# A change to a kernel

A Trainium2 kernel in raw Bass. Each change is traced through the code before it is run; then its result is given, and at the end why.

## The inputs

The reference program's inputs, by name, type and shape:

~~~text
x: float32 [16, 128, 256]
ctx_1024: float32 [16, 128, 256]
L0_attn_in_proj_w: float32 [5, 256, 640]
L0_attn_conv_w: float32 [5, 512, 4]
L0_attn_conv_b: float32 [5, 512]
L0_attn_out_proj_w: float32 [5, 512, 256]
L0_attn_ssm_ln_g: float32 [5, 256]
L0_attn_ssm_ln_b: float32 [5, 256]
L0_attn_wq: float32 [256, 1024]
L0_attn_wk: float32 [256, 1024]
L0_attn_wv: float32 [256, 1024]
L0_attn_wo: float32 [1024, 256]
L0_attn_attn_ln_g: float32 [256]
L0_attn_attn_ln_b: float32 [256]
L0_xattn_W_q: float32 [256, 256]
L0_xattn_b_q: float32 [256]
L0_xattn_W_k: float32 [256, 256]
L0_xattn_b_k: float32 [256]
L0_xattn_W_v: float32 [256, 256]
L0_xattn_b_v: float32 [256]
L0_xattn_W_o: float32 [256, 256]
L0_xattn_b_o: float32 [256]
L0_ffn_router_kernel_DE: float32 [256, 8]
L0_ffn_kernel_gating_EDF: float32 [8, 256, 512]
L0_ffn_kernel_up_EDF: float32 [8, 256, 512]
L0_ffn_kernel_down_EFD: float32 [8, 512, 256]
L1_attn_Wq: float32 [256, 256]
L1_attn_Wk: float32 [256, 256]
L1_attn_Wv: float32 [256, 256]
L1_xattn_inv_scale_factor: float32 [1, 1]
L1_xattn_ln1_w: float32 [256]
L1_xattn_ln1_b: float32 [256]
L1_xattn_ln2_w: float32 [256]
L1_xattn_ln2_b: float32 [256]
L1_xattn_ln3_w: float32 [256]
L1_xattn_ln3_b: float32 [256]
L1_xattn_ln4_w: float32 [256]
L1_xattn_ln4_b: float32 [256]
L1_ffn_rhs: float32 [256, 256]
~~~

## The kernel

This version passes the check below. Parts that the changes do not touch are left out, as marked.

~~~python
from contextlib import ExitStack
import concourse.bass as bass
from concourse import mybir
F32 = mybir.dt.float32
F32R = mybir.dt.float32r
BF16 = mybir.dt.bfloat16
I32 = mybir.dt.int32
U32 = mybir.dt.uint32
ALU = mybir.AluOpType
ACT = mybir.ActivationFunctionType
AX = mybir.AxisListType
P = 128
SEQS = 16
# ... lines 14 to 31 left out
def first_norms(nc, io, mem):
# ... lines 33 to 94 left out
    def turn(pe, h):
# ... lines 96 to 98 left out
        for s in range(2):
            for k in range(KD):
                col = k * D + s * P
                tr = pe.transpose(psum[6 + h % 2][:, col:col + P],
# ... lines 103 to 106 left out
def split_w_in(pool, mem, layer, part, in_use=None):
# ... lines 108 to 116 left out
def keep_at_work(pe, mem, bank, products):
    ident = mem["ident"]
    for _ in range(products):
        pe.matmul(mem["psum"][bank][:, 0:P], ident[:, :], ident[:, :], start=True, stop=True)
def stage_ssm(nc, ctx, io, mem):
# ... lines 122 to 176 left out
    with nc.Block() as block:
# ... lines 178 to 199 left out
        def _(pe):
# ... lines 201 to 286 left out
            keep_at_work(pe, mem, 0, 28)
            for h in range(2):
                start["turn"](pe, h)
            keep_at_work(pe, mem, 0, 12)
# ... lines 291 to 306 left out
            keep_at_work(pe, mem, 1, 20)
# ... lines 308 to 316 left out
            keep_at_work(pe, mem, 1, 4)
        @block.scalar
        def _(act):
# ... lines 320 to 339 left out
            def silu(layer, g, chunks, first=False):
                n = layer * GROUPS + g
                for c in chunks:
# ... lines 343 to 345 left out
                    act.activation(u_hi[:, g % 2, c, :], conv[:, c, :], ACT.Silu)
                    act.activation(conv[:, c, :], conv[:, c, :], ACT.Silu).then_inc(u_ready, 1)
# ... lines 348 to 369 left out
            act.activation(uw[:, 0, 0:1], mem["neg_one"][:, 0:1], ACT.Silu)
# ... lines 371 to 636 left out
def stage_self_attention(nc, ctx, io, mem):
# ... lines 638 to 677 left out
    S, JOB, PT = psum[0:2], psum[2:4], psum[4:6]
# ... lines 679 to 693 left out
    def tensor(pe, following):
# ... lines 695 to 714 left out
        for m in range(LAST_TICK + 1):
# ... lines 716 to 740 left out
            if 0 <= t < TICKS and t % 2 == 1:
# ... lines 742 to 758 left out
                if m == TICKS:
                    pe.wait_ge(masked, TICKS)
                    keep_at_work(pe, mem, 0, 8)
# ... lines 762 to 773 left out
    def scalar(act, following):
# ... lines 775 to 783 left out
        for m in range(LAST_TICK + 1):
            if m < TICKS:
                act.wait_ge(max_ready, m + 1)
                for i in range(4):
                    e = act.activation(prob[:, m % 4, i, :], prob[:, m % 4, i, :], ACT.Exp,
# ... lines 789 to 806 left out
    def vector(dve, following):
# ... lines 808 to 821 left out
        for m in range(LAST_TICK + 1):
# ... lines 823 to 832 left out
            if 0 <= t < TICKS:
                dve.wait_ge(exp_ready, t + 1)
                dve.reciprocal(inv[:, t % 4, :], total[:, t % 4, :]).then_inc(inv_ready, 1)
# ... lines 836 to 904 left out
EXPERTS = 8
FFN = 512
# ... lines 907 to 959 left out
def stage_cross_attention(nc, low, high, io, mem, attention, cross_handles):
# ... lines 961 to 1014 left out
    S, PT_BANK = psum[0:4], psum[4:6]
# ... lines 1016 to 1064 left out
    def gpsimd(pool, steps):
# ... lines 1066 to 1092 left out
        for phase, n, r in steps:
            at = slice(n * PAIR, (n + 1) * PAIR)
            wide = lambda t: t.unsqueeze(2).broadcast_to([P, PAIR, D])
# ... lines 1096 to 1101 left out
            elif phase == "norm":
                if n > 0:
                    pool.wait_ge(tr_ready, n)
                pool.tensor_tensor(z[:, :, :], X[:, at, :], wide(mv[:, at, 0]), ALU.subtract).then_inc(centred, 1)
                pool.wait_ge(centred, n + 1)
                pool.wait_ge(rstd_ready, n + 1)
                pool.tensor_tensor(z[:, :, :], z[:, :, :], wide(rstd[:, at]), ALU.mult).then_inc(z_ready, 1)
# ... lines 1109 to 1122 left out
    def vector(dve, steps):
# ... lines 1124 to 1133 left out
        for phase, n, r in steps:
# ... lines 1135 to 1204 left out
            elif phase == "invert_sums":
                dve.wait_ge(exp_ready[r], n + 1)
                dve.reciprocal(inv[:, n % 2, r, :], total[:, n % 2, r, :]).then_inc(inv_ready[r], 1)
# ... lines 1208 to 1217 left out
    def scalar(act, steps):
        for phase, n, r in steps:
            if phase == "exps":
# ... lines 1221 to 1223 left out
                for i in range(4):
                    e = act.activation(prob[:, n % 2, r, i, :], S[r][:, i * P:(i + 1) * P], ACT.Exp,
# ... lines 1226 to 1240 left out
    def tensor(pe, steps):
        for phase, n, r in steps:
# ... lines 1243 to 1282 left out
            elif phase == "turn_next":
# ... lines 1284 to 1291 left out
                if n == PAIRS - 1:
                    keep_at_work(pe, mem, 3, 3)
            elif phase == "logits":
                if n == 0:
                    pe.wait_ge(router_loaded, 16)
                pe.wait_ge(next_copied, n + 1)
                for s in range(PAIR):
                    for k in range(KD):
                        mm = pe.matmul(psum[6][:, s * EXPERTS:(s + 1) * EXPERTS], next_t[:, k, s * P:(s + 1) * P],
                                       router[:, k * EXPERTS:(k + 1) * EXPERTS], start=(k == 0), stop=(k == KD - 1))
                mm.then_inc(logits_ready, 1)
                if n == PAIRS - 1:
                    keep_at_work(pe, mem, 3, 18)
            elif phase == "scores":
                G, s = divmod(n, PAIR)
                pe.wait_ge(k_copied, G + 1)
                pe.wait_ge(q_copied, G + 1)
                if n >= 1:
                    for done in exp_ready:
                        pe.wait_ge(done, n)
                else:
                    pe.wait_ge(attention["masked"], 4 * SEQS)
                    pe.wait_ge(q_copied, EARLY)
                for c in range(KD):
                    for r in range(TILES):
                        rows = slice(r * ROWT, (r + 1) * ROWT)
                        mm = pe.matmul(S[r][:, c * 2 * P:(c + 1) * 2 * P], q_t[rows, G % 2, c, s * P:(s + 1) * P],
                                       k_t[rows, G % 2, :, c, s * P:(s + 1) * P], start=True, stop=True,
                                       tile_position=(r * ROWT, 0))
                        if c == KD - 1:
                            mm.then_inc(s_ready[r], 1)
                if n == 0:
                    pe.wait_ge(attention["y_added"], 2 * SEQS - 1)
                    keep_at_work(pe, mem, 6, 20)
            elif phase == "turn_probs":
                pe.wait_ge(prob_ready[r], n + 1)
                copied = n * PAIR + r // 2
                if copied > 0:
                    pe.wait_ge(pt_copied[r % 2], copied)
                else:
                    pe.wait_ge(attention[("pt_dve", "pt_act")[r % 2]], 2 * SEQS)
                for i in range(4):
                    tr = pe.transpose(PT_BANK[r % 2][:, i * P:(i + 1) * P], prob[:, n % 2, r, i, :], ident[:, :])
                tr.then_inc(pt_ready[r], 1)
                if n == SEQS - 1 and r == 2:
                    keep_at_work(pe, mem, 3, 4)
            elif phase == "outputs":
                G, s = divmod(n, PAIR)
                pe.wait_ge(v_copied, G + 1)
                if n >= 1:
                    pe.wait_ge(y_added, n)
                else:
                    pe.wait_ge(attention["y_added"], 2 * SEQS)
                for copied in pt_copied:
                    pe.wait_ge(copied, 2 * n + 2)
                for i in range(4):
                    c, par = divmod(i, 2)
                    for r in range(TILES):
                        rows = slice(r * ROWT, (r + 1) * ROWT)
                        mm = pe.matmul(OT[rows, c * P:(c + 1) * P],
                                       v[:, G % 2, par, s, c * P + r * ROWT:c * P + (r + 1) * ROWT], prob_t[:, n % 2, r, i, :],
                                       start=(par == 0), stop=(par == 1), tile_position=(0, r * ROWT))
                mm.then_inc(ot_ready, 1)
            elif phase == "project_o":
                if n == 0:
                    pe.wait_ge(w_loaded[3], 16)
                pe.wait_ge(o_ready, n + 1)
                for k in range(KD):
# ... lines 1360 to 1366 stand in the diff
        "vector": ("selections", "measure", "copy_k", "copy_q", "copy_v", "maxima", "invert_sums", "copy_probs", "copy_out", "add", "rank", "measure_next", "norm_next", "copy_next", "copy_logits"),
        "gpsimd": ("invert", "norm", "share_out", "add_bias", "invert_next")}
    steps = {"tensor": tensor, "scalar": scalar, "vector": vector, "gpsimd": gpsimd}
    def following(engine):
        def then(eng, m):
            steps[engine](eng, early_turns(m, phases[engine]))
            if m in LEAD:
                steps[engine](eng, turns(phases[engine], LEAD[m - 1] if m - 1 in LEAD else -1, LEAD[m]))
        return then
    def rest(engine, eng):
        steps[engine](eng, turns(phases[engine], LEAD[max(LEAD)], float("inf")))
    return {"sync": sync, "following": following, "rest": rest, "logits_copied": logits_copied, "z_stored": z_stored,
            "x_stored": x_stored, "spares_stored": spares_stored, "consts": consts, "handles": cross_handles}
def stage_experts(nc, ctx, io, mem, cross):
    X, ident, psum = mem["x"], mem["ident"], mem["psum"]
    sb = lambda name, shape, dt=F32: ctx.enter_context(nc.sbuf_tensor("e_" + name, shape, dt))
    sem = lambda name: mem["sems"]("e_" + name)
    W = mem["expert_raw"]
    z_rows, x_rows, share_rows = mem["z_rows"], mem["x_rows"], mem["share_rows"]
    kept = mem["kept"]
    table = lambda name: sb(name, [P, SEQS, EXPERTS])
    logit, iota = kept["logit"], kept["iota"]
    left, cand = table("left"), table("cand")
    hots = sb("hots", [P, CHOICES, SEQS, EXPERTS])
    first_hot, second_hot = hots[:, 0, :, :], hots[:, 1, :, :]
    col = {name: sb(name, [P, SEQS]) for name in ("l1", "l2", "sum", "p1", "p2", "at1", "at2", "below", "e2", "e", "gap", "w1", "w2")}
    less, prob, spot = table("less"), table("prob"), table("spot")
    picked = sb("picked", [P, CHOICES, SEQS, EXPERTS])
    share = sb("share", [P, SEQS, EXPERTS])
    either, earlier, ones_bf, before_e, fills = (kept[x] for x in ("either", "earlier", "ones_bf", "before_e", "fills"))
    over, tiles = sb("over", [P, EXPERTS, SEQS]), sb("tiles", [P, EXPERTS])
    carried, base = sb("carried", [P, EXPERTS, EXPERTS]), sb("base", [P, EXPERTS])
    pos, pos_int = sb("pos", [P, CHOICES * SEQS]), sb("pos_int", [P, CHOICES * SEQS], U32)
    lane_int, in_tile = sb("lane_int", [P, CHOICES * SEQS], U32), sb("in_tile", [P, CHOICES * SEQS])
    lane, lane_no, spare, tile_start, seq_no = (kept[x] for x in ("lane", "lane_no", "spare", "tile_start", "seq_no"))
    lane_hot = mem["l_store"][:, :].bitcast(BF16).rearrange("p (n t) -> p n t", t=P)
    token = sb("token", [P, CHOICES * SEQS, 3, SLOT_TILES + 1], BF16)
    reached = token[:, :, 2, :]
    summed = sb("summed", [P, 3, SLOT_TILES + 1])
    numbered, spared = sb("numbered", [P, SLOT_TILES + 1]), sb("spared", [P, SLOT_TILES + 1])
    index = sb("index", [P, SLOT_TILES], U32)
    share_at = sb("share_at", [P, SLOT_TILES], U32)
    passed, expert_of = sb("passed", [P, SLOT_TILES, EXPERTS - 1]), sb("expert_of", [P, SLOT_TILES])
    weights_at = sb("weights_at", [P, SLOT_TILES], I32)
    rows = sb("rows", [P, 3, D])
    rows_hi, rows_lo = kept["rows_hi"], mem["rows_lo"]
    w_hi, w_lo = mem["wide_w"]
    gate, h = sb("gate", [P, 2, FFN]), sb("h", [P, 2, FFN])
    h_t = sb("h_t", [P, 2, KF, P])
    y = sb("y", [P, 3, D])
    weight = sb("weight", [P, SLOT_TILES])
    context, cv, ck_t, rows4, gains = mem["cv"], mem["cv"], mem["ck_t"], mem["rows4"], mem["gains"]
    c_stats, c_mv, c_rstd, c_shift = sb("c_stats", [P, SEQS, 6]), sb("c_mv", [P, SEQS, 2]), sb("c_rstd", [P, SEQS]), sb("c_shift", [P, SEQS])
    cn = kept["next_z"]
    wf, wfq, diag, wt = mem["wf"], sb("wfq", [P, KD, D], BF16), picked[:, :, :, :].rearrange("p c b e -> p c (b e)"), mem["wt"]
    wq, wk = (mem["l_w"][:, i, :].rearrange("p (k n) -> p k n", k=KD) for i in range(2))
    ones = kept["ones"]
    qk_ready, wtr_ready, scales_ready, prepared = (sem(n) for n in ("qk_ready", "wtr_ready", "scales_ready", "prepared"))
    factor, inv_factor = sb("factor", [P, 1]), sb("inv_factor", [P, 1])
    w_amax, w_scale, w_inv = (sb(n, [P, KD]) for n in ("w_amax", "w_scale", "w_inv"))
    c_loaded = [sem(f"c_loaded{G}") for G in range(GROUPS)]
    c_measured, c_var_ready, c_rstd_ready, c_shift_ready = sem("c_measured"), sem("c_var_ready"), sem("c_rstd_ready"), sem("c_shift_ready")
    cn_ready, ct_ready, ck_copied, cv_ready = sem("cn_ready"), sem("ct_ready"), sem("ck_copied"), sem("cv_ready")
    l_loaded, p_loaded, w_step = sem("l_loaded"), sem("p_loaded"), sem("w_step")
    consts, z_stored, x_stored, spares_stored = cross["consts"], cross["z_stored"], cross["x_stored"], cross["spares_stored"]
    share_ready, share_stored, share_at_ready, weighed = sem("share_ready"), sem("share_stored"), sem("share_at_ready"), [sem(f"weighed{i}") for i in range(3)]
    route_step, route_exp, route_done = sem("route_step"), sem("route_exp"), sem("route_done")
# ... lines 1434 to 1456 left out
    def then(dve, op):
        count[0] += 1
        op.then_inc(route_step, 1)
        dve.wait_ge(route_step, count[0])
    def rank(dve, i, seqs):
        shape = [P, seqs.stop - seqs.start, EXPERTS]
        wide = lambda name: col[name][:, seqs].unsqueeze(2).broadcast_to(shape)
        values, value, at, hot = (logit, "l1", "at1", first_hot) if i <= RANKED else (left, "l2", "at2", second_hot)
        stage = i if i <= RANKED else i - RANKED - 1
        if stage == 0:
            then(dve, dve.tensor_reduce(col[value][:, seqs], values[:, seqs, :], AX.X, ALU.max))
        elif stage == 1:
            then(dve, dve.tensor_tensor(cand[:, seqs, :], values[:, seqs, :], wide(value), ALU.is_equal))
        elif stage == 2:
            then(dve, dve.scalar_tensor_tensor(out=cand[:, seqs, :], in0=cand[:, seqs, :], scalar=-float(EXPERTS),
                                               in1=iota[:, seqs, :], op0=ALU.mult, op1=ALU.add))
        elif stage == 3:
            then(dve, dve.tensor_reduce(col[at][:, seqs], cand[:, seqs, :], AX.X, ALU.min))
        elif stage == 4:
            then(dve, dve.tensor_tensor(hot[:, seqs, :], cand[:, seqs, :], wide(at), ALU.is_equal))
        else:
            then(dve, dve.scalar_tensor_tensor(out=left[:, seqs, :], in0=first_hot[:, seqs, :], scalar=-1e30,
                                               in1=logit[:, seqs, :], op0=ALU.mult, op1=ALU.add))
    mem["rank"], mem["rank_consts"] = rank, CONSTS
    h_on_act = lambda t: 1 <= t <= SEQS // 2 or (turns_context(t) and t % 2 == 0)
    def offset(engine, t):
        return engine.value_load(weights_at[0:1, t:t + 1], min_val=0, max_val=(EXPERTS - 1) * EXPERT_COLS)
    def turned_h(t):
        return HT[t % 2][:, :].rearrange("p (f t) -> p f t", f=KF)
    def sync(sp):
        sp.wait_ge(share_ready, 1)
        sp.dma_start(share_rows[0:SEQS * P * EXPERTS].rearrange("(b t e) a -> t b (e a)", t=P, e=EXPERTS),
                     share[:, :, :]).then_inc(share_stored, 16)
        sp.wait_ge(rank_ready, 1)
        for G in range(GROUPS):
            sp.dma_start(context[:, G * GS:(G + 1) * GS, :], io["ctx_1024"][G * GS:(G + 1) * GS].rearrange(
                "b t d -> t b d")).then_inc(c_loaded[G], 16)
        sp.dma_start(gains[:, :, :], io["qk_gains_laid"]).then_inc(p_loaded, 16)
        sp.dma_start(factor[:, :], io["L1_xattn_inv_scale_factor"].broadcast_to([P, 1])).then_inc(p_loaded, 16)
        for i, name in enumerate(("ln3_w", "ln3_b", "ln4_w", "ln4_b")):
            sp.dma_start(rows4[:, i, :], io["L1_xattn_" + name].unsqueeze(0).broadcast_to([P, D])).then_inc(p_loaded, 16)
        sp.wait_ge(sum_ready, 1)
        for i, name in enumerate(("Wq", "Wk", "Wv")):
            sp.dma_start(mem["l_w"][:, i, :], io["L1_attn_" + name + "_laid"]).then_inc(l_loaded, 16)
        sp.dma_start(wf[:, :, :], io["rhs_laid"]).then_inc(l_loaded, 16)
        last = SLOT_TILES - 1
        sp.wait_ge(y_sent[last % 3], 16 * (last // 3) + 16)
        for G in range(PAIRS_EARLY):
            mem["load_pair"](sp, G)
    def gpsimd(pool):
        def fetch_rows(t):
            if t >= 3:
                pool.wait_ge(zt_ready, t - 2)
            pool.indirect_dma_start(out=rows[:, t % 3, :], out_offset=None, in_=z_rows,
                                    in_offset=bass.IndirectOffsetOnAxis(ap=index[:, t:t + 1], axis=0)).then_inc(gathered[t % 3], 16)
        def fetch_weight(t):
            if t == 0:
                pool.wait_ge(share_at_ready, 1)
                pool.wait_ge(share_stored, 16)
            pool.indirect_dma_start(out=weight[:, t:t + 1], out_offset=None, in_=share_rows,
                                    in_offset=bass.IndirectOffsetOnAxis(ap=share_at[:, t:t + 1], axis=0)).then_inc(weighed[t % 3], 16)
        def add_rows(t):
            pool.wait_ge(y_copied, t + 1)
            if t >= 1:
                pool.wait_ge(y_sent[(t - 1) % 3], 16 * ((t - 1) // 3) + 16)
            else:
                pool.wait_ge(x_stored, 16 * PAIRS)
            pool.indirect_dma_start(out=x_rows, out_offset=bass.IndirectOffsetOnAxis(ap=index[:, t:t + 1], axis=0),
                                    in_=y[:, t % 3, :], in_offset=None, compute_op=ALU.add).then_inc(y_sent[t % 3], 16)
        pool.wait_ge(z_stored, 16 * PAIRS)
        pool.wait_ge(spares_stored, 48)
        pool.wait_ge(index_ready, 1)
        for t in range(SLOT_TILES + 3):
            if t < SLOT_TILES:
                fetch_rows(t)
            if 2 <= t < SLOT_TILES + 2:
                fetch_weight(t - 2)
            if t >= 3:
                add_rows(t - 3)
            if 6 <= t < 14:
                for handle in cross["handles"][t - 6::8]:
                    pool.sem_clear(handle)
            if t == 11:
                pool.wait_ge(c_var_ready, 1)
                pool.tensor_tensor(c_rstd[:, :], c_rstd[:, :], mem["neghalf"][:, :], ALU.pow).then_inc(c_rstd_ready, 1)
    def tensor(pe):
        pe.wait_ge(consts, CONSTS)
        pe.wait_ge(either_ready, 1)
        pe.matmul(RANK, earlier[:, :], either[:, :, :].rearrange("p b e -> p (b e)"), start=True, stop=False,
                  skip_group_check=True)
        for b in range(SEQS):
            mm = pe.matmul(RANK[:, (b + 1) * EXPERTS:], ones_bf[:, :],
# ... lines 1549 to 1555 stand in the diff
            pe.wait_ge(hot_ready, i // HOTS_AT_ONCE + 1)
            pe.wait_ge(token_seq, i // CHOICES + 1)
            mm = pe.matmul(SUM, lane_hot[:, n, :], token[:, n, :, :].rearrange("p a t -> p (a t)"),
                           start=(i == 0), stop=(i == CHOICES * SEQS - 1))
        mm.then_inc(sum_ready, 1)
        keep_at_work(pe, mem, 3, 26)
        def turn_rows(t):
            pe.wait_ge(gathered[t % 3], 16 * (t // 3) + 16)
            if t >= 1:
                pe.wait_ge(rows_split, t)
            if turns_context(t - 1):
                pe.wait_ge(ck_copied, (t - C_TURN) * KD)
            if turns_context(t):
                pe.wait_ge(cn_ready, t - C_TURN + 1)
                for k in range(KD):
                    tr = pe.transpose(CT[:, k * P:(k + 1) * P], cn[:, t % 2, k * P:(k + 1) * P], ident[:, :])
                tr.then_inc(ct_ready, 1)
            for k in range(KD):
                tr = pe.transpose(ZT[:, k * P:(k + 1) * P], rows[:, t % 3, k * P:(k + 1) * P], ident[:, :])
            tr.then_inc(zt_ready, 1)
        def widen(t, i, bank, ready):
            for k in range(KD):
                pe.wait_ge(w_split[i], t * KD + k + 1)
                mm = product(pe, bank[:, :], [x[:, t % 2, k, :] for x in (rows_hi, rows_lo)],
                             [x[:, i, k, :] for x in (w_hi, w_lo)], k == 0, k == KD - 1)
            mm.then_inc(ready, 1)
        def turn_h(t):
            pe.wait_ge(h_ready, t + 1)
            if t >= 2:
                pe.wait_ge(ht_copied, t - 1)
            for f in range(KF):
                tr = pe.transpose(HT[t % 2][:, f * P:(f + 1) * P], h[:, t % 2, f * P:(f + 1) * P], ident[:, :])
            tr.then_inc(ht_ready, 1)
        def down(t, at):
            pe.wait_ge(ht_copied, t + 1)
            if t >= 1:
                pe.wait_ge(y_copied, t)
            for f in range(KF):
                mm = pe.matmul(Y, h_t[:, t % 2, f, :], W[:, bass.ds(at + (DOWN_AT + f * D), D)],
                               start=(f == 0), stop=(f == KF - 1))
            mm.then_inc(down_ready, 1)
        pe.wait_ge(weights_at_ready, 1)
        ahead = offset(pe, 0)
# ... lines 1599 to 1604 stand in the diff
                pe.wait_ge(rows_split, t + 1)
                if t >= 2:
                    pe.wait_ge(silu_ready, t - 1)
                widen(t, 0, GATE[t % 2], gate_ready)
            if t >= 1:
                turn_h(t - 1)
            if t < SLOT_TILES:
                if t >= 2:
                    pe.wait_ge(h_ready, t - 1)
                widen(t, 1, UP[t % 2], up_ready)
            if t + 1 < SLOT_TILES:
                turn_rows(t + 1)
            if t >= 1:
                down(t - 1, previous)
            previous = here
            if t + 1 < SLOT_TILES:
                ahead = offset(pe, t + 1)
        QK, FT, SCALES = GATE[(SLOT_TILES - 2) % 2], UP[(SLOT_TILES - 2) % 2], HT[(SLOT_TILES - 2) % 2]
        pe.wait_ge(l_loaded, 64)
        for i in range(KD):
            for j in range(KD):
                mm = pe.matmul(QK[:, i * D:(i + 1) * D], wq[:, j, i * P:(i + 1) * P], wk[:, j, :], start=(j == 0), stop=(j == KD - 1))
        mm.then_inc(qk_ready, 1)
        pe.wait_ge(w_step, 9)
        for c in range(KD):
            for k in range(KD):
                tr = pe.transpose(FT[:, :].bitcast(BF16)[:, k * D + c * P:k * D + (c + 1) * P],
                                  wfq[:, c, k * P:(k + 1) * P], mem["ident_bf"][:, :])
        tr.then_inc(wtr_ready, 1)
        for c in range(KD):
            mm = pe.matmul(SCALES[:, c * P:(c + 1) * P], ones[:, :], diag[:, c, :], start=True, stop=True)
        mm.then_inc(scales_ready, 1)
        keep_at_work(pe, mem, 0, 18)
    def scalar(act):
        act.wait_ge(route_exp, 1)
        act.activation(prob[:, :, :], less[:, :, :], ACT.Exp).then_inc(route_done, 1)
        act.wait_ge(route_exp, 2)
        act.activation(col["e2"][:, :], col["below"][:, :], ACT.Exp).then_inc(route_done, 1)
        act.wait_ge(consts, CONSTS)
        act.wait_ge(reached_ready, 1)
        act.activation(token[:, :, 1, :], reached[:, :, :], ACT.Copy, scale=lane_no[:, 0:1]).then_inc(token_lane, 1)
# ... lines 1646 to 1653 stand in the diff
                act.wait_ge(up_ready, t - 1)
            act.activation(rows_hi[:, t % 2, :, :], ZT.rearrange("p (k t) -> p k t", k=KD), ACT.Copy).then_inc(zt_copied, 1)
        def copy_keys(t):
            if turns_context(t):
                act.wait_ge(rows_split, t + 1)
                b = t - C_TURN
                if b == 0:
                    act.wait_ge(p_loaded, 96)
                for k in range(KD):
                    act.activation(ck_t[:, k, b * P:(b + 1) * P], CT[:, k * P:(k + 1) * P], ACT.Identity, bias=gains[:, 3, k:k + 1],
                                   scale=gains[:, 2, k:k + 1]).then_inc(ck_copied, 1)
        def normalise_context(b):
            if b == 0:
                act.wait_ge(c_shift_ready, 1)
            if b >= 2:
                act.wait_ge(ct_ready, b - 1)
            act.activation(cn[:, (C_TURN + b) % 2, :], context[:, b, :], ACT.Identity, bias=c_shift[:, b:b + 1],
                           scale=c_rstd[:, b:b + 1]).then_inc(cn_ready, 1)
        def silu(t):
            act.wait_ge(gate_ready, t + 1)
            if t >= 2:
                act.wait_ge(h_ready, t - 1)
            act.activation(gate[:, t % 2, :], GATE[t % 2][:, :], ACT.Silu).then_inc(silu_ready, 1)
        def split_high(t, at, i):
            if t >= 1:
                act.wait_ge((gate_ready, up_ready)[i], t)
            for k in range(KD):
                act.activation(w_hi[:, i, k, :], W[:, bass.ds(at + ((GATE_AT, UP_AT)[i] + k * FFN), FFN)],
                               ACT.Copy).then_inc(hi_ready[i], 1)
        def copy_h(t):
            act.wait_ge(ht_ready, t + 1)
            if t >= 2:
                act.wait_ge(down_ready, t - 1)
            act.activation(h_t[:, t % 2, :, :], turned_h(t), ACT.Copy).then_inc(ht_copied, 1)
        def copy_y(t):
            act.wait_ge(down_ready, t + 1)
            if t >= 3:
                act.wait_ge(y_sent[t % 3], 16 * (t // 3))
            act.wait_ge(weighed[t % 3], 16 * (t // 3) + 16)
            act.activation(y[:, t % 3, :], Y, ACT.Copy, scale=weight[:, t:t + 1]).then_inc(y_copied, 1)
        act.wait_ge(x_stored, 16 * PAIRS)
        act.wait_ge(weights_at_ready, 1)
        at = offset(act, 0)
        for e in range(EXPERTS):
# ... lines 1698 to 1703 stand in the diff
            if more:
                at = offset(act, t + 1)
            if t == 0:
                split_high(1, at, 0)
            if t < SLOT_TILES:
                silu(t)
            if t >= 1 and h_on_act(t):
                copy_h(t - 1)
            if more:
                if t > 0:
                    split_high(t + 1, at, 0)
                copy_rows(t + 1)
                split_high(t + 1, at, 1)
                copy_keys(t + 1)
            if t >= 1:
                copy_y(t - 1)
            if turns_context(t + 2):
                normalise_context(t + 2 - C_TURN)
        QK, FT, SCALES = GATE[(SLOT_TILES - 2) % 2], UP[(SLOT_TILES - 2) % 2], HT[(SLOT_TILES - 2) % 2]
        act.wait_ge(qk_ready, 1)
        act.activation(mem["qk"], QK[:, :].rearrange("p (k n) -> p k n", k=KD), ACT.Copy).then_inc(prepared, 1)
        act.wait_ge(wtr_ready, 1)
        act.activation(mem["wfq_t"], FT[:, :].bitcast(BF16)[:, 0:KD * D].rearrange("p (k n) -> p k n", k=KD),
                       ACT.Copy).then_inc(prepared, 1)
        act.wait_ge(scales_ready, 1)
        act.activation(mem["col_scale"], SCALES[:, 0:D], ACT.Copy).then_inc(prepared, 1)
    def vector(dve):
        wide = lambda name: col[name][:, :].unsqueeze(2).broadcast_to([P, SEQS, EXPERTS])
        dve.wait_ge(cross["logits_copied"], PAIRS)
        dve.wait_ge(consts, CONSTS)
        for i in range(2 * RANKED + 1):
            rank(dve, i, slice(SEQS - PAIR, SEQS))
        dve.tensor_tensor(either[:, 0:SEQS, :], first_hot, second_hot, ALU.add).then_inc(either_ready, 1)
        dve.tensor_tensor(less[:, :, :], logit[:, :, :], wide("l1"), ALU.subtract).then_inc(route_exp, 1)
        dve.tensor_tensor(col["below"][:, :], col["l2"][:, :], col["l1"][:, :], ALU.subtract).then_inc(route_exp, 1)
        dve.wait_ge(rank_ready, 1)
        held = RANK[:, SEQS * EXPERTS:].unsqueeze(2).broadcast_to([P, EXPERTS, SEQS])
        then(dve, dve.tensor_tensor(over[:, :, :], held, fills[:, :].unsqueeze(1).broadcast_to([P, EXPERTS, SEQS]), ALU.is_gt))
        then(dve, dve.tensor_reduce(tiles[:, :], over[:, :, :], AX.X, ALU.add))
        then(dve, dve.tensor_tensor(carried[:, :, :], before_e[:, :, :],
                               tiles[:, :].unsqueeze(1).broadcast_to([P, EXPERTS, EXPERTS]), ALU.mult))
        then(dve, dve.tensor_reduce(base[:, :], carried[:, :, :], AX.X, ALU.add))
        then(dve, dve.tensor_tensor(spot[:, :, :], RANK[:, 0:SEQS * EXPERTS].rearrange("p (b e) -> p b e", b=SEQS),
                               base[:, :].unsqueeze(1).broadcast_to([P, SEQS, EXPERTS]), ALU.add))
        then(dve, dve.tensor_tensor(picked[:, :, :, :], hots[:, :, :, :],
                               spot[:, :, :].unsqueeze(1).broadcast_to([P, CHOICES, SEQS, EXPERTS]), ALU.mult))
        then(dve, dve.tensor_reduce(pos[:, :], picked[:, :, :, :].rearrange("p c b e -> p (c b) e"), AX.X, ALU.add))
        then(dve, dve.tensor_copy(pos_int[:, :], pos[:, :]))
        then(dve, dve.tensor_scalar(lane_int[:, :], pos_int[:, :], P - 1, None, ALU.bitwise_and))
        dve.tensor_copy(in_tile[:, :], lane_int[:, :]).then_inc(in_tile_ready, 1)
        N, T = CHOICES * SEQS, SLOT_TILES + 1
        dve.tensor_tensor(reached, pos[:, :].unsqueeze(2).broadcast_to([P, N, T]),
                          tile_start[:, :].unsqueeze(1).broadcast_to([P, N, T]), ALU.is_ge).then_inc(reached_ready, 1)
        dve.wait_ge(in_tile_ready, 1)
        for i in range(N):
            n = chosen(i)
            hot = dve.tensor_scalar(lane_hot[:, n, :], lane[:, :], in_tile[:, n:n + 1], None, ALU.is_equal)
            if i % HOTS_AT_ONCE == HOTS_AT_ONCE - 1:
                hot.then_inc(hot_ready, 1)
        later = EXPERTS - 1
        then(dve, dve.tensor_tensor(passed[:, :, :], tile_start[:, 0:SLOT_TILES].unsqueeze(2).broadcast_to([P, SLOT_TILES, later]),
                               base[:, 1:].unsqueeze(1).broadcast_to([P, SLOT_TILES, later]), ALU.is_ge))
        dve.wait_ge(sum_ready, 1)
        then(dve, dve.tensor_copy(summed[:, :, :], SUM.rearrange("p (a t) -> p a t", a=3)))
        then(dve, dve.scalar_tensor_tensor(out=numbered[:, :], in0=summed[:, 0, :], scalar=float(P), in1=summed[:, 1, :],
                                      op0=ALU.mult, op1=ALU.add))
        then(dve, dve.scalar_tensor_tensor(out=spared[:, :], in0=summed[:, 2, :], scalar=spare[:, 0:1], in1=numbered[:, :],
                                      op0=ALU.mult, op1=ALU.subtract))
        dve.scalar_tensor_tensor(out=index[:, :], in0=spared[:, 1:], scalar=spare[:, 0:1], in1=spared[:, 0:SLOT_TILES],
                                 op0=ALU.add, op1=ALU.subtract).then_inc(index_ready, 1)
        then(dve, dve.tensor_reduce(expert_of[:, :], passed[:, :, :], AX.X, ALU.add))
        dve.tensor_scalar(weights_at[:, :], expert_of[:, :], float(EXPERT_COLS), None, ALU.mult).then_inc(weights_at_ready, 1)
        dve.wait_ge(index_ready, 1)
        dve.scalar_tensor_tensor(out=share_at[:, :], in0=index[:, :], scalar=float(EXPERTS), in1=expert_of[:, :],
                                 op0=ALU.mult, op1=ALU.add).then_inc(share_at_ready, 1)
        dve.wait_ge(route_done, 2)
        then(dve, dve.tensor_reduce(col["sum"][:, :], prob[:, :, :], AX.X, ALU.add))
# ... lines 1781 to 1793 stand in the diff
                dve.wait_ge(down_ready, t - 1)
            dve.tensor_copy(h_t[:, t % 2, :, :], turned_h(t)).then_inc(ht_copied, 1)
        def split_low(t, at, i, k):
            dve.wait_ge(hi_ready[i], t * KD + k + 1)
            dve.tensor_tensor(w_lo[:, i, k, :], W[:, bass.ds(at + ((GATE_AT, UP_AT)[i] + k * FFN), FFN)],
                              w_hi[:, i, k, :].bitcast(F32), ALU.subtract).then_inc(w_split[i], 1)
        def rows_low(t):
            dve.wait_ge(zt_copied, t + 1)
            dve.tensor_tensor(rows_lo[:, t % 2, :, :], ZT.rearrange("p (k t) -> p k t", k=KD),
                              rows_hi[:, t % 2, :, :].bitcast(F32), ALU.subtract).then_inc(rows_split, 1)
        def fuse(t):
            dve.wait_ge(silu_ready, t + 1)
            dve.wait_ge(up_ready, t + 1)
            if t >= 2:
                dve.wait_ge(ht_ready, t - 1)
            dve.tensor_tensor(h[:, t % 2, :], gate[:, t % 2, :], UP[t % 2][:, :], ALU.mult).then_inc(h_ready, 1)
        def measure_context(t):
            seqs = range(2 * t - 2, 2 * t)
            dve.wait_ge(c_loaded[seqs[0] // GS], 16)
            for b in seqs:
                dve.bn_stats(c_stats[:, b, :], context[:, b, :]).then_inc(c_measured, 1)
            dve.wait_ge(c_measured, 4 * t - 2)
            for b in seqs:
                dve.bn_aggr(c_mv[:, b, :], c_stats[:, b, :]).then_inc(c_measured, 1)
        def value_of_context(b):
            dve.wait_ge(cn_ready, b + 1)
            if b == 0:
                dve.wait_ge(p_loaded, 96)
            dve.scalar_tensor_tensor(out=wt[:, b % KD, :], in0=context[:, b, :], scalar=c_mv[:, b, 0:1], in1=rows4[:, 0, :],
                                     op0=ALU.subtract, op1=ALU.mult).then_inc(cv_ready, 1)
            dve.wait_ge(cv_ready, 2 * b + 1)
            dve.scalar_tensor_tensor(out=cv[:, b, :], in0=wt[:, b % KD, :], scalar=c_rstd[:, b:b + 1], in1=rows4[:, 1, :],
                                     op0=ALU.mult, op1=ALU.add).then_inc(cv_ready, 1)
        done = [0]
        def step(op):
            done[0] += 1
            op.then_inc(w_step, 1)
            dve.wait_ge(w_step, done[0])
        W_SCALE = C_TURN + SEQS + 1
        dve.wait_ge(weights_at_ready, 1)
        at = offset(dve, 0)
        for i in range(2):
# ... lines 1836 to 1841 stand in the diff
                copy_h(t - 1)
            if more:
                at = offset(dve, t + 1)
                split_low(t + 1, at, 0, 0)
            if t == 0:
                rows_low(1)
            if t < SLOT_TILES:
                fuse(t)
            if more:
                if t > 0:
                    rows_low(t + 1)
                split_low(t + 1, at, 0, 1)
                for k in range(KD):
                    split_low(t + 1, at, 1, k)
            if 1 <= t <= SEQS // 2:
                measure_context(t)
            elif t == SEQS // 2 + 1:
                dve.wait_ge(c_measured, 2 * SEQS)
                dve.tensor_scalar(c_rstd[:, :], c_mv[:, :, 1], EPS, None, ALU.add).then_inc(c_var_ready, 1)
            elif t == SEQS // 2 + 3:
                dve.wait_ge(c_rstd_ready, 1)
                dve.scalar_tensor_tensor(out=c_shift[:, :], in0=c_mv[:, :, 0], scalar=-1.0, in1=c_rstd[:, :],
                                         op0=ALU.mult, op1=ALU.mult).then_inc(c_shift_ready, 1)
            elif turns_context(t):
                value_of_context(t - C_TURN)
            elif t == W_SCALE:
                dve.wait_ge(l_loaded, 64)
                dve.wait_ge(cv_ready, 2 * SEQS)
                step(dve.tensor_reduce(w_amax[:, :], wf[:, :, :], AX.X, ALU.max, apply_absolute_value=True))
                step(dve.tensor_scalar(w_scale[:, :], w_amax[:, :], 1e-12, 1.0 / INT8_MAX, ALU.max, ALU.mult))
                step(dve.reciprocal(w_inv[:, :], w_scale[:, :]))
            elif t == W_SCALE + 1:
                for c in range(KD):
                    step(dve.tensor_scalar(wt[:, c, :], wf[:, c, :], w_inv[:, c:c + 1], MAGIC, ALU.mult, ALU.add))
            elif t == W_SCALE + 2:
                step(dve.tensor_scalar(wt[:, :, :], wt[:, :, :], -MAGIC, INT8_MAX, ALU.add, ALU.min))
                step(dve.tensor_scalar(wfq[:, :, :], wt[:, :, :], -INT8_MAX, None, ALU.max))
            elif t == W_SCALE + 3:
                for c in range(KD):
                    step(dve.tensor_scalar(diag[:, c, :], ident[:, :], w_scale[:, c:c + 1], None, ALU.mult))
            elif t == W_SCALE + 4:
                step(dve.reciprocal(inv_factor[:, :], factor[:, :]))
                step(dve.tensor_scalar(mem["scaled"][:, :, :], gains[:, 0:2, :], inv_factor[:, 0:1], None, ALU.mult))
    return {"sync": sync, "gpsimd": gpsimd, "tensor": tensor, "scalar": scalar, "vector": vector}
MAGIC = 1.5 * 2.0 ** 23
INT8_MAX = 127.0
PAIRS_EARLY = 2
QUANTISED_ON_ACT = 3
CHAIN = {name: at for at, name in (
    (0, "measure_a"), (199, "norm_a"), (202, "invert_a"), (230, "turn_a"), (248, "copy_zt"), (260, "copy_q"), (274, "project_q"),
    (278, "copy_v"), (282, "project_v"), (289, "scores"), (296, "exps"), (304, "turn_probs"), (305, "maxima"),
    (306, "copy_probs"), (309, "outputs"), (322, "invert_sums"), (341, "add"), (343, "invert_x"), (349, "measure_x"),
    (353, "norm_x"), (368, "copy_cq"), (368, "turn_x"), (384, "add_b4"), (394, "cexps"), (398, "cscores"), (405, "turn_cprobs"),
    (408, "copy_cprobs"), (410, "cmaxima"), (415, "coutputs"), (433, "norm_o"), (437, "square_sums"), (446, "measure_o"),
    (456, "invert_o"), (462, "gain_o"), (475, "add_o"), (493, "norm_f"), (499, "measure_f"), (505, "invert_f"), (531, "scale_f"),
    (532, "quantise"), (532, "turn_f"), (544, "copy_f"), (571, "multiply"), (583, "store"), (675, "add_f"))}
APART = 60
BETWEEN = {("cscores", PAIRS - 2): 14, ("turn_cprobs", PAIRS - 2): 4, ("cscores", PAIRS - 1): 5, ("turn_cprobs", PAIRS - 1): 7,
           ("multiply", PAIRS - 3): 10, ("turn_f", PAIRS - 2): 3, ("multiply", PAIRS - 2): 22, ("turn_f", PAIRS - 1): 2}
def in_turn(*phases):
    places = sorted((CHAIN[phase] + APART * G, G, phase) for phase in phases for G in range(PAIRS))
    return [(phase, G) for _, G, phase in places]
def pair_norm(nc, ctx, mem, name):
    norm = {"neghalf": mem["neghalf"]}
    for what, shape in (("stats", [P, SEQS, 6]), ("mv", [P, SEQS, 2]), ("ve", [P, SEQS]), ("neg_mean", [P, SEQS]), ("shift", [P, SEQS])):
        norm[what] = ctx.enter_context(nc.sbuf_tensor(f"{name}_{what}", shape, F32))
    for what in ("measured", "var_ready", "neg_mean_ready", "rstd_ready", "shift_ready", "z_ready"):
        norm[what] = mem["sems"](f"{name}_{what}")
# ... lines 1910 to 1932 left out
def stage_second_layer(nc, ctx, io, mem, out):
# ... lines 1934 to 1960 left out
    wide = lambda i: rows[:, i, :].unsqueeze(1).broadcast_to([P, PAIR, D])
# ... lines 1962 to 1970 left out
    TR, Q, S, O, CT, CS, CO, F = psum
# ... lines 1972 to 1975 left out
    with nc.Block() as block:
# ... lines 1977 to 1985 left out
        def _(pool):
# ... lines 1987 to 1990 left out
            for phase, G in in_turn("invert_a", "invert_x", "add_b4", "invert_o", "gain_o", "invert_f", "add_f"):
# ... lines 1992 to 1995 left out
                elif phase == "add_b4":
                    pool.wait_ge(norm_x["z_ready"], (G + 1) * PAIR)
                    pool.tensor_tensor(x_pair(G), x_pair(G), wide(3), ALU.add).then_inc(xb_ready, 1)
                elif phase == "invert_o":
                    pair_invert(pool, norm_o, G, neg_one)
                elif phase == "gain_o":
                    pool.wait_ge(norm_o["z_ready"], (G + 1) * PAIR)
                    pool.tensor_tensor(o[:, G % 2, :, :], o[:, G % 2, :, :], wide(2), ALU.mult).then_inc(og_ready, 1)
# ... lines 2004 to 2009 left out
        def _(pe):
# ... lines 2011 to 2029 left out
            keep_at_work(pe, mem, 0, 21)
            for phase, G in in_turn("turn_a", "project_q", "project_v", "scores", "turn_probs", "outputs", "turn_x", "cscores",
# ... lines 2032 to 2097 left out
                keep_at_work(pe, mem, 1, BETWEEN.get((phase, G), 0))
        @block.scalar
        def _(act):
            def exponentials(bank, probs, maxima, sums, G, ready):
                for s in range(PAIR):
                    b = G * PAIR + s
                    e = act.activation(probs[:, s, :], bank[:, s * P:(s + 1) * P], ACT.Exp, bias=maxima[:, b:b + 1],
# ... lines 2105 to 2182 left out
        def _(dve):
# ... lines 2184 to 2188 left out
            for phase, G in in_turn("measure_a", "maxima", "invert_sums", "add", "measure_x", "cmaxima", "square_sums", "measure_o",
# ... lines 2190 to 2198 left out
                elif phase == "invert_sums":
                    dve.wait_ge(exp_ready, G + 1)
                    dve.reciprocal(inv[:, at], total[:, at]).then_inc(inv_ready, 1)
# ... lines 2202 to 2232 left out
                elif phase == "scale_f":
# ... lines 2234 to 2238 left out
                    dve.reciprocal(inv_scale[:, at], scale[:, at]).then_inc(q_step, 1)
# ... lines 2240 to 2261 left out
        mem = {"psum": [ctx.enter_context(nc.psum_tensor(f"bank{i}", [P, BANK], F32)) for i in range(8)]}
# ... lines 2263 to 2448 left out
~~~

## The check

Each version is built for the chip and then run in the instruction-level simulator with its race detector on. The run must end, and the outputs must be finite and agree with the reference within bounds. A version can fail by a data race, a semaphore race, a deadlock, NaN or inf, wrong values, a read of memory that it has not written, or a refusal by the build. The simulator fills memory that was never written with NaN and refuses most reads of bytes that still belong to an earlier tile. The race detector takes semaphore waits and drains, with what follows from them, as order. Queue order serves between TensorE's matmuls and transposes, except in the row-tile case below; on another engine it does not order a compute instruction's write after an earlier compute instruction's read, whatever the distance. It also counts as data races, when nothing orders them, two engines on one PSUM bank and 32-partition quadrant, reads included; two matmuls from different row tiles of one tiling mode into one bank and quadrant; and two Pool instructions in which different Q7 cores both read or both write the same 16 partitions, the cores being counted from each operand's start partition. A wait on an engine's compute instruction covers its earlier compute instructions. Most reads of SBUF or PSUM bytes last written under another tensor's name are refused, padding included.

## Change 1, to the kernel above

~~~diff
--- before.py
+++ after.py
@@ -1360,7 +1360,7 @@
                     mm = pe.matmul(Y, o[:, k, :], wo[:, k, :], start=(k == 0), stop=(k == KD - 1))
                 mm.then_inc(y_ready, 1)
                 if n == SEQS - 1:
-                    keep_at_work(pe, mem, 3, 14)
+                    keep_at_work(pe, mem, 3, 6)
     phases = {
         "tensor": ("project_k", "project_v", "turn_z", "project_q", "scores", "turn_probs", "outputs", "project_o", "turn_next", "logits"),
         "scalar": ("copy_k_odd", "copy_z", "exps", "copy_probs"),
@@ -1549,7 +1549,7 @@
                            either[:, b, :].unsqueeze(1).broadcast_to([P, SEQS - b, EXPERTS]),
                            start=False, stop=(b == SEQS - 1), skip_group_check=True)
         mm.then_inc(rank_ready, 1)
-        keep_at_work(pe, mem, 3, 32)
+        keep_at_work(pe, mem, 3, 27)
         pe.wait_ge(token_lane, 1)
         for i in range(CHOICES * SEQS):
             n = chosen(i)
@@ -1599,6 +1599,7 @@
         turn_rows(0)
         for e in range(EXPERTS):
             pe.wait_ge(mem["expert_loaded"][e], 16)
+        keep_at_work(pe, mem, 3, 4)
         for t in range(SLOT_TILES + 1):
             if t < SLOT_TILES:
                 here = ahead
@@ -1646,8 +1647,6 @@
         of_choice = lambda x, b: x.rearrange("p (c b) t -> p c b t", c=CHOICES)[:, :, b, :]
         for b in range(SEQS):
             act.activation(of_choice(token[:, :, 0, :], b), of_choice(reached[:, :, :], b), ACT.Copy, scale=float(b)).then_inc(token_seq, 1)
-        act.wait_ge(route_exp, 3)
-        act.activation(col["e"][:, :], col["gap"][:, :], ACT.Exp).then_inc(route_done, 1)
         def copy_rows(t):
             act.wait_ge(zt_ready, t + 1)
             if t >= 2:
@@ -1698,6 +1697,9 @@
             act.wait_ge(mem["expert_loaded"][e], 16)
         for i in range(2):
             split_high(0, at, i)
+        act.wait_ge(route_exp, 3)
+        act.activation(col["e"][:, :], col["gap"][:, :], ACT.Exp).then_inc(route_done, 1)
+        act.activation(gate[:, 1, 0:SEQS], col["e"][:, :], ACT.Silu)
         copy_rows(0)
         for t in range(SLOT_TILES + 1):
             more = t + 1 < SLOT_TILES
@@ -1781,13 +1783,6 @@
         then(dve, dve.reciprocal(col["p1"][:, :], col["sum"][:, :]))
         then(dve, dve.tensor_tensor(col["p2"][:, :], col["e2"][:, :], col["p1"][:, :], ALU.mult))
         dve.tensor_tensor(col["gap"][:, :], col["p2"][:, :], col["p1"][:, :], ALU.subtract).then_inc(route_exp, 1)
-        dve.wait_ge(route_done, 3)
-        then(dve, dve.tensor_scalar(col["sum"][:, :], col["e"][:, :], 1.0, None, ALU.add))
-        then(dve, dve.reciprocal(col["w1"][:, :], col["sum"][:, :]))
-        then(dve, dve.tensor_tensor(col["w2"][:, :], col["e"][:, :], col["w1"][:, :], ALU.mult))
-        then(dve, dve.tensor_tensor(first_hot, first_hot, wide("w1"), ALU.mult))
-        then(dve, dve.tensor_tensor(second_hot, second_hot, wide("w2"), ALU.mult))
-        dve.tensor_tensor(share[:, :, :], first_hot, second_hot, ALU.add).then_inc(share_ready, 1)
         def copy_h(t):
             dve.wait_ge(ht_ready, t + 1)
             if t >= 2:
@@ -1836,6 +1831,13 @@
             for k in range(KD):
                 split_low(0, at, i, k)
         rows_low(0)
+        dve.wait_ge(route_done, 3)
+        then(dve, dve.tensor_scalar(col["sum"][:, :], col["e"][:, :], 1.0, None, ALU.add))
+        then(dve, dve.reciprocal(col["w1"][:, :], col["sum"][:, :]))
+        then(dve, dve.tensor_tensor(col["w2"][:, :], col["e"][:, :], col["w1"][:, :], ALU.mult))
+        then(dve, dve.tensor_tensor(first_hot, first_hot, wide("w1"), ALU.mult))
+        then(dve, dve.tensor_tensor(second_hot, second_hot, wide("w2"), ALU.mult))
+        dve.tensor_tensor(share[:, :, :], first_hot, second_hot, ALU.add).then_inc(share_ready, 1)
         for t in range(SLOT_TILES + 1):
             more = t + 1 < SLOT_TILES
             if t >= 1 and not h_on_act(t):
~~~

### Trace

1. The diff, hunk by hunk.
 - Cross `project_o`: filler products in bank 3 go from 14 to 6.
 - Experts, after `rank_ready`: filler in bank 3 goes from 32 to 27.
 - After `turn_rows(0)` and the `expert_loaded` waits: 4 new fillers in bank 3.
 - ACT: `wait_ge(route_exp, 3)` and the Exp of `gap` into `col["e"]` leave their place after the `token_seq` copies.
 - ACT: they reappear after `split_high(0, at, i)`, followed by a new Silu from `col["e"]` into `gate[:, 1, 0:SEQS]`.
 - DVE: the block from `wait_ge(route_done, 3)` to `share_ready` leaves its place after `gap`.
 - DVE: the same block reappears after `rows_low(0)`.

2. Fillers with lower counts. `keep_at_work` carries no increment, so no semaphore value depends on 14 or 32. Bank 3 was already written at both points, and fewer writes add no access.

3. New 4 fillers. Does bank 3 hold something being read then? `turn_rows(0)` has just raised `zt_ready`, so ACT may read ZT in `copy_rows(0)`. The lines that assign ZT, CT, GATE, UP and HT to banks are left out. The 26 fillers after `sum_ready` already show that SUM is not in bank 3, since DVE reads it then. If bank 3 is an UP or GATE bank, its first product has `k == 0` as start and follows on the same PE queue. No fault can be shown from printed lines.

4. Deadlock over the moved blocks. DVE raises `route_exp` to 3 at `gap`, then waits `weights_at_ready`, then `hi_ready` in `split_low(0)`. ACT raises `hi_ready` in `split_high(0)`, ahead of its wait for 3. ACT then does Exp (`route_done` 3), Silu and `copy_rows(0)`, whose `zt_ready` 1 comes from PE `turn_rows(0)` after `gathered[0]`. DVE `rows_low(0)` follows `zt_copied` 1, then waits `route_done` 3, already on its way. The chain ends.

5. Does the later `share_ready` starve Pool or SP? Pool issues `fetch_rows` 0, 1, 2 before `fetch_weight(0)` waits `share_stored`. `fetch_rows(3)` comes behind it and needs `zt_ready` 1, met before. Of Pool's gathers, DVE's share block, behind `rows_low(0)`, needs only `gathered[0]`, issued before that wait; SP stores the shares, and `share_stored` reaches 16. ACT's first `weighed` wait is in `copy_y(0)` at t = 1. `c_loaded`, also later now, is first awaited by DVE at t = 1, after share. No cycle.

6. Moved DVE block. `col["sum"]` is rewritten after its reader, the reciprocal, was closed by `then`. Each dependent step uses `then`, and no other `then` call lies in between, so `route_step` counts stay in sequence. `first_hot` and `second_hot` have no other writer in the gap; `diag` lies over `picked`, not `hots`.

7. Scratch write. Does the dummy Silu collide with `silu(1)` on `gate[:, 1, :]`? The dummy precedes `copy_rows(0)`; `zt_copied` leads DVE to `rows_split` 1, PE to `gate_ready` 1, and ACT waits that in `silu(0)`. The wait on the later ACT copy covers the dummy, so the two writes are ordered. Both shapes are [128, 16] fp32, legal for ACT.

8. The dummy's read. The producer is `act.activation(col["e"][:, :], col["gap"][:, :], ACT.Exp).then_inc(route_done, 1)`. The very next instruction is `act.activation(gate[:, 1, 0:SEQS], col["e"][:, :], ACT.Silu)`. Is there a wait on ACT between them? None: `route_done` 3 is awaited only by DVE. Both touch the same 64 bytes per partition, the first as writer, the second as reader. The Trainium skill's Vector engine page measures same-engine read-after-write without a semaphore as stale, and names a ScalarE accumulator output used as the next `scale` too. For a plain ACT output it gives no measurement, but the check counts waits and drains as order, and queue order only for TensorE.

9. Against this, the passing `silu` reads `conv` and then rewrites it on ACT with no wait. That is a write after a read; no printed ACT pair reads a fresh result unwaited. DVE code waits after each such result, as with `in_tile_ready` and `index_ready`.

10. Weighing: deadlock, counts and shares close; the bank map stays unseen. The unordered read of `col["e"]` is present on every schedule, and its value is only scratch, so wrong outputs are not its form. The forecast is a data race on `col["e"]`.

Verdict before the run: it fails with a data race (chance of passing: 20 in 100).

### Result

The version failed with a data race.

~~~text
RaceCondition: Single-core race (core 0)
READ(e_e) without proper synchronization with prior op WRITE(e_e) which is Activation instruction #1228, but this READ is only synchronized with Activation instructions through #1223.
Prior Instruction I-10094 : ACT Activation wait:S[s_attn_hi_ready]>=3 out=[dt.float32@e_e_set:[[16, 128], [1, 16]]] in=[dt.float32@e_gap_set:[[16, 128], [1, 16]], 0, 1, 0] func=ActivationFunctionType.Exp  update:S[s_tr_low]++1
Current Instruction I-10095 : ACT Activation out=[dt.float32@e_gate_set+512:[[1024, 128], [1, 16]]] in=[dt.float32@e_e_set:[[16, 128], [1, 16]], 0, 1, 0] func=ActivationFunctionType.Silu 
~~~

## Trying a fix

Step 8 found this fault. The Silu I-10095 reads `e_e`, which the Exp I-10094, Activation instruction #1228, wrote; the read is synchronized with Activation only through #1223. The Exp's own increment, `route_done` 3, needs a wait on ACT before the Silu.

~~~diff
--- before.py
+++ after.py
@@ -1700,4 +1700,5 @@
         act.wait_ge(route_exp, 3)
         act.activation(col["e"][:, :], col["gap"][:, :], ACT.Exp).then_inc(route_done, 1)
+        act.wait_ge(route_done, 3)
         act.activation(gate[:, 1, 0:SEQS], col["e"][:, :], ACT.Silu)
         copy_rows(0)
~~~

Only ACT raises `route_done`, three times in all, and the third increment sits on the Exp, so the new wait orders the read after that write and always ends. It adds no increment and changes no count. DVE still waits for 3 separately. The scratch row of `gate` is written before `silu(1)`, as step 7 traced. What remains open is bank 3 under the four new filler products, whose map is left out. Chance of passing: 88 in 100.

The patched version passed the check.

The run confirms that a wait on `route_done` 3 between the Exp and the Silu closes the race, and that no further fault shows in the check; the patched version was not run on a chip. The patch cures the fault. It keeps the whole change and adds only one wait on ACT. The printed lines show no second place to mend. The bank of the four new products was not tested alone.

## Why change 1 failed

By the check's text, only waits and drains order a read after a write on ACT; queue order serves between TensorE instructions alone. Before the change, the printed reader of `col["e"]` was DVE, behind its own wait.

On a chip, a stale value would do no harm by the printed code: `silu(1)` overwrites those elements of `gate` before `fuse(1)` reads them, and `col["e"]` is unaffected.

The trace in hindsight. Step 8 decided it, and the message bears it out. The 64 bytes per partition recount as 16 elements of 4 bytes. Step 3 rested on left-out bank assignments. The patched version keeps the 4 added fillers in bank 3, the moved blocks of steps 4 to 6 and the scratch write of step 7, so its pass settles those doubts for the check only.

To carry over. When an instruction is added behind another on the same engine, check whether its input is an earlier instruction's fresh output: under this checker, on ACT as on every engine but TensorE, the read needs a wait that covers the producer, or a drain, or else an input already waited for.
